# Four-layer graph network: filters, masked cosine attention, gated message update, self and neighbour weights

A Trainium2 kernel in raw Bass, and a series of changes to it. Each change is traced through the code, then its result is given.

The passes use eight PSUM banks of 512 columns, so `BK` is 8, `N` is 4096, and six passes (q = 0 to 5) multiply node features by the transposed adjacency in 64 tiles of 128 by 2048. The sync queue streams tiles through the four-slot ring `raw` (some stay in `kept_tile`), the scalar engine copies each into a float32r high part `aH` (or `onceH`), the vector engine subtracts to get `aL` (or `onceL`), and the tensor engine accumulates three products per tile. Between passes 3 and 4, sixteen super blocks of two row blocks form scores, add the mask, take a softmax with its maximum, transpose and sum. Counting semaphores order the engines: `aH_ready` and `aL_ready` count splits, `aH_used` and `tile_used` count consumed tiles, `m_ready` counts mask chunks, and `tile_landed` and `kept_landed` count loads.

## The inputs

The reference program's inputs, by name, type and shape:

~~~text
x: float32 [4096, 128]
adj: float32 [4096, 4096]
L0_gnn_W1: float32 [128, 128]
L0_gnn_f1: float32 [4096]
L0_gnn_W2: float32 [128, 128]
L0_gnn_f2: float32 [4096]
L1_gnn_beta: float32 [1]
L2_gnn_W_msg: float32 [128, 128]
L2_gnn_b_msg: float32 [128]
L2_gnn_W_ih: float32 [384, 128]
L2_gnn_W_hh: float32 [384, 128]
L2_gnn_b_ih: float32 [384]
L2_gnn_b_hh: float32 [384]
L3_gnn_W_self: float32 [128, 128]
L3_gnn_W_neigh: float32 [128, 128]
~~~

## The kernel

This version passes the check below. Parts that the changes do not touch are left out, as marked.

~~~python
from contextlib import ExitStack
import concourse.bass as bass
from concourse import mybir
ALU = mybir.AluOpType
ACT = mybir.ActivationFunctionType
AX = mybir.AxisListType
F32 = mybir.dt.float32
F32R = mybir.dt.float32r
I32 = mybir.dt.int32
RMAX = bass.bass_isa.ReduceOp.max
D = 128
BANK = 512
BPB = BANK // D
MASK = 1.0e9
COS_EPS = 1e-7
LN_EPS = 1e-5
TINY = 1e-30
PRODUCT_SAFE = 0.7
LOWEST = -3.4028234e38
EARLY = {"f1": None, "f2": None, "W1": D, "W2": D, "ident": D, "bm": 1, "bih": 3, "bhh": 3, "beta": 1}
LATE = {"WmT": D, "WihT": 3 * D, "WhhT": 3 * D, "Ws": D, "Wn": D}
def columns_of(names, NB):
    at, where = 0, {}
    for name, width in names.items():
        where[name] = (at, NB if width is None else width)
        at += where[name][1]
    return where, at
def build(nc, x_rows, adjT, adj, early, late, norms, out):
    N = adj.shape[0]
    NB = N // D
    BK = N // BANK
    HALF = N // 2
    HBK = BK // 2
    TILES = 2 * NB
    RING = 4
    SPLIT_ONCE = (16, NB + 3, NB + 6, NB + 9)
    KEPT = tuple(range(8, TILES, 16))
    CH = 1024
    NCH = N // CH
    NSB = NB // 2
    NBATCH = NB // 2
    LEAD = 4
    SCALE_STEPS = 8
    EARLY_LN = NB - 2 * BPB
    HIGH_BY_DVE = (1, 7, 11, 15)
    X_LOADS = ((0, 1), (1, HBK), (HBK, BK))
    GRU_AT = ((2, 5, 8, 11), (0, 2, 4, 6))
    NORM_AT = ((11, 17), (8, 12))
    HIGH_AT = ((15, 16, 21, 22), (12, 13, 16, 17))
    TURN_AT = (18, 20, 23, 25)
    SELF_AT = (20, 22, 25, 27)
    UNIT_AT, X1_AT = (13, 15, 18, 20), (25, 27)
    X2_LOW_AT = {4: 5, 5: 7, 6: 12, 7: 13}
    EARLY_TILES, FILL_FROM = 4, 6
    EARLY_HIGH = {1: (0, 0), 2: (0, 1), 4: (1, 0), 6: (1, 1), 8: (2, 0), 9: (2, 1), 12: (3, 0), 13: (3, 1)}
    EARLY_LOW = {3: (0, 0), 4: (0, 1), 8: (1, 0), 9: (1, 1), 10: (2, 0), 12: (2, 1), 14: (3, 0)}
    X1_BY_ACT, X2_BY_POOL = 2, 6
    ORDER0 = tuple((r, 2 * h + i) for h in range(2) for r in range(2) for i in range(2))
    early_at, early_width = columns_of(EARLY, NB)
    late_at, late_width = columns_of(LATE, NB)
    def gn(q, t):
        return q * TILES + t
    def is_kept(q, t):
        return q >= 4 and t in KEPT
    def is_split_once(q, t):
        return q < 4 and t in SPLIT_ONCE
# ... lines 67 to 73 left out
    with ExitStack() as ctx:
        def sb(name, shape, dt=F32):
            return ctx.enter_context(nc.sbuf_tensor(name, shape, dt))
# ... lines 77 to 80 left out
        def sem(name):
            return ctx.enter_context(nc.semaphore(name))
# ... lines 83 to 125 left out
        ps = ctx.enter_context(nc.psum_tensor("ps", [D, 8, BANK], F32))
        def p(name, a=0, b=None):
            t, (at, w) = (par, early_at[name]) if name in EARLY else (lpar, late_at[name])
            return t[:, at + a:at + (w if b is None else b)]
        def chunk(t, c):
            return t[:, c * BANK:(c + 1) * BANK]
        def block(t, b):
            return t[:, b * D:(b + 1) * D]
# ... lines 134 to 146 left out
        S_BANKS, PT_BANKS, O_BANK, OT_BANK = (0, 2), (4, 5), 6, 7
# ... lines 148 to 151 left out
        BY_ACT = [k for k in range(NBATCH) if k not in HIGH_BY_DVE]
        def a_tiles(q, t):
            if is_split_once(q, t):
                i = SPLIT_ONCE.index(t)
                return onceH[i][:, :], onceL[i][:, :]
            slot = buf_place[q, t] % 2
            return aH[:, slot, :], aL[:, slot, :]
# ... lines 159 to 162 left out
        def a_source(q, t):
            if is_kept(q, t):
                return kept_tile[KEPT.index(t)]
            return raw[:, ring_place[q, t] % RING, :]
# ... lines 167 to 251 left out
        def wait_bank(eng, q, b):
# ... lines 253 to 255 left out
            else:
                eng.wait_ge(bank_done, (2 * q + h) * (HBK - 1) + j + 1)
        def masks_of_row(sbi, r):
            if sbi == 0:
                return max(n for n, at in enumerate(ORDER0) if at[0] == r) + 1
            return sbi * 2 * NCH + (r + 1) * NCH
# ... lines 262 to 264 left out
        def _(sp):
            adjT_tiles = adjT.rearrange("(b q) (h c) -> h b q c", q=D, h=2)
            adj_rows = adj.rearrange("(b q) c -> b q c", q=D)
            def load_kept(t):
                sp.dma_start(kept_tile[KEPT.index(t)], adjT_tiles[t // NB, t % NB]).then_inc(kept_landed[KEPT.index(t)], 16)
            def load_tile(q, t):
                s = ring_place[q, t]
                if s >= RING and (q, t) not in first_after_rows:
                    sp.wait_ge(aL_ready, splits_with[ring_tiles[s - RING]])
                sp.dma_start(raw[:, s % RING, :], adjT_tiles[t // NB, t % NB]).then_inc(tile_landed[s % RING], 16)
            of_ring = [at for at in ring_tiles if at[0] >= 4]
            first_after_rows = of_ring[:RING]
            last_in_slot = {ring_place[at] % RING: at for at in ring_tiles if at[0] < 4}
            for i, (a, b) in enumerate(X_LOADS):
                cols = slice(a * BANK, b * BANK)
                sp.dma_start(xrow[:, cols], x_rows[:, cols]).then_inc(x_landed[i], 16)
                if i == 0:
                    load_tile(0, 0)
# ... lines 283 to 286 left out
            for q, t in ring_tiles[RING:]:
                if q < 4:
                    load_tile(q, t)
                if (q, t) == (0, NB // 2):
                    sp.dma_start(par[:], early).then_inc(par_landed, 16)
            for h in range(2):
                for r in range(2):
                    sp.wait_ge(aL_ready, splits_with[last_in_slot[2 * r + h]])
                    sp.dma_start(rowbuf[:, r, h * HALF:(h + 1) * HALF],
                                 adj_rows[r, :, h * HALF:(h + 1) * HALF]).then_inc(half_landed[2 * h + r], 16)
            sp.wait_ge(uT_ready, 1)
            sp.dma_start(norms, uT).then_inc(u_written, 16)
            sp.wait_ge(u_written, 16)
            sp.wait_ge(proj_done, 4 * BK)
            sp.wait_ge(unitT_done, BK)
            sp.dma_start(xT[:, 0:N], norms.rearrange("b d -> (b d)").partition_broadcast(D)).then_inc(urow_landed, 16)
            sp.wait_ge(urow_landed, 16)
            for sbi in range(1, NSB):
                for r in range(2):
                    sp.wait_ge(m_ready, masks_of_row(sbi - 1, r))
                    sp.dma_start(rowbuf[:, r, :], adj_rows[sbi * 2 + r]).then_inc(row_landed[r], 16)
            for r in range(2):
                sp.wait_ge(m_ready, masks_of_row(NSB - 1, r))
                for at in first_after_rows[2 * r:2 * r + 2]:
                    load_tile(*at)
            sp.wait_ge(s_ready, NB * NCH)
            for t in KEPT:
                load_kept(t)
            for n, at in enumerate(of_ring[RING:]):
                load_tile(*at)
                if n == 8:
                    sp.wait_ge(pv_done, NSB * NBATCH)
                    sp.dma_start(lpar[:], late).then_inc(late_landed, 16)
            out_blocks = out.rearrange("(b q) d -> q b d", q=D)
            for c in range(BK):
                if c < HBK:
                    sp.wait_ge(last_by_act, c + 1)
                elif c < HBK + 2:
                    sp.wait_ge(last_by_dve, c - HBK + 1)
                elif c == HBK + 2:
                    sp.wait_ge(last_by_act, HBK + 1)
                else:
                    sp.wait_ge(last_by_dve, 3)
                    sp.wait_ge(last_by_act, HBK + 2)
                sp.dma_start(out_blocks[:, c * BPB:(c + 1) * BPB, :],
                             chunk(xrow, c).rearrange("p (b d) -> p b d", d=D)).then_inc(out_written, 16)
            sp.wait_ge(out_written, 16 * BK)
        @block_ctx.gpsimd
        def _(pool):
            def normalise(ln, c):
# ... lines 337 to 339 left out
                ins.then_inc(x_by_pool, 1)
            def low_of_x(split, c):
                pool.wait_ge(yH_ready, split * BK + c + 1)
                pool.wait_ge(yL_ready, split * BK + c)
                pool.tensor_tensor(chunk(yL, c), chunk(xrow, c), chunk(yH, c).bitcast(F32), ALU.subtract).then_inc(yL_ready, 1)
            def stage_unit(sbi, r):
                rb = sbi * 2 + r
                if sbi >= 1:
                    pool.wait_ge(s_ready, masks_of_row(sbi - 1, r))
                if rb > 0:
                    pool.wait_ge(bw_ready, rb)
# ... lines 351 to 356 left out
                pool.wait_ge(bw_step, rb * 3 + 3)
                pool.tensor_tensor(wL[:, r, :], tmp, wH[:, r, :].bitcast(F32), ALU.subtract).then_inc(bw_ready, 1)
            def mask_bias(r, h, nth):
                pool.wait_ge(deg_done, nth)
# ... lines 361 to 365 left out
            pool.wait_ge(unit_by_act, HBK)
            pool.wait_ge(tile_used, 4 * TILES)
            for h in range(2):
                normalise(1, X1_BY_ACT + h)
# ... lines 370 to 392 left out
                    for h in range(2):
                        mask_bias(r, h, (sbi * 2 + r) * 2 + h + 1)
            pool.wait_ge(rstd_ready, 3)
            for c in range(X2_BY_POOL):
                normalise(2, c)
                if c >= 2:
                    low_of_x(5, c - 2)
        @block_ctx.scalar
        def _(act):
            def split_high(q, t, part=None):
                if (q, t) not in splits_with:
                    return
                if not is_kept(q, t):
                    s = ring_place[q, t]
                    act.wait_ge(tile_landed[s % RING], 16 * (s // RING + 1))
                elif q == 4:
                    act.wait_ge(kept_landed[KEPT.index(t)], 16)
                before = a_before(q, t)
                if q == 4 and t < 2:
                    act.wait_ge(pt_ready, (NSB - 1) * NBATCH)
                elif before is not None:
                    act.wait_ge(aH_used, gn(*before) + 1)
                    act.wait_ge(aL_ready, splits_with[before])
                cols = slice(0, HALF) if part is None else slice(part * CH, (part + 1) * CH)
                ins = nc.scalar.activation(a_tiles(q, t)[0][:, cols], a_source(q, t)[:, cols], ACT.Copy)
                if part != 0:
                    ins.then_inc(aH_ready, 1)
            def high(c, src):
                nc.scalar.activation(chunk(yH, c), src, ACT.Copy).then_inc(yH_ready, 1)
            def turned_sums(q, b, func=ACT.Copy):
                wait_bank(act, q, b)
                if q * BK + b >= HBK:
                    act.wait_ge(proj_done, q * BK + b - HBK + 1)
                nc.scalar.activation(turned[b % HBK], ps[:, b, :], func).then_inc(g_ready, 1)
            def high_of_filtered(q, c):
                act.wait_ge(z_ready, q * BK + c + 1)
                act.wait_ge(tile_used, q * TILES + NB + BPB * (c + 1))
                high(c, filtered[c % HBK])
            def high_of_x(ln, c):
# ... lines 432 to 444 left out
            def root(n, lo, hi):
                w = slice(0, 2) if n < 2 else slice(0, 1)
                act.wait_ge(var_ready, n + 1)
                nc.scalar.activation(s2[:, w, lo:hi], s1[:, w, lo:hi], ACT.Sqrt).then_inc(root_ready, 1)
            def degrees(rb, h):
                sbi, r = divmod(rb, 2)
                if sbi == 0:
                    act.wait_ge(half_landed[2 * h + r], 16)
                elif h == 0:
                    act.wait_ge(row_landed[r], 16 * sbi)
                t = rowbuf[:, r, h * HALF:(h + 1) * HALF]
                nc.scalar.activation(t, t, ACT.Copy, accum_out=degp[:, bass.ds(rb, 1), h]).then_inc(deg_done, 1)
            def exponent(rb, slot, c):
                if c == 0:
                    act.wait_ge(max_ready, rb + 1)
                t = rows_of[slot][:, c * CH:(c + 1) * CH]
                nc.scalar.activation(t, t, ACT.Exp, bias=nmax[:, bass.ds(rb, 1)],
                                     accum_out=psums[:, bass.ds(rb, 1), c]).then_inc(exp_done, 1)
            def unit_high(c):
                act.wait_ge(unitT_done, c + 1)
                nc.scalar.activation(chunk(unitH, c), ps[:, c, :], ACT.Copy).then_inc(unitH_ready, 1)
            for t in range(TILES):
                if t == 0:
# ... lines 468 to 484 left out
            for q in (1, 2, 3):
                for t in range(TILES):
# ... lines 487 to 496 left out
                    if q == 3:
# ... lines 498 to 509 left out
                        for c in range(X1_BY_ACT):
                            if u == X1_AT[c]:
                                normalise(c, x_by_act)
                            if u == X1_AT[c] + 3:
                                act.wait_ge(tile_used, gn(3, NB + BPB * (c + 1)))
                                high_of_x(1, c)
            for b in range(HBK, BK):
# ... lines 517 to 525 left out
            act.wait_ge(unormT_done, 1)
            nc.scalar.activation(uT, ps[0:NB, OT_BANK, 0:D], ACT.Copy).then_inc(uT_ready, 1)
            for c in range(HBK, BK):
                unit_high(c)
            degrees(1, 1)
            high_of_x(1, X1_BY_ACT + 1)
            def turned_high(sbi, k):
                n = sbi * NBATCH + k
                act.wait_ge(pt_ready, n + 1)
                if n >= 2:
                    act.wait_ge(pv_done, n - 1)
                nc.scalar.activation(ptH[:, k % 2, :], ps[:, PT_BANKS[k % 2], :], ACT.Copy).then_inc(ptH_ready, 1)
            def o_copy(sbi):
                act.wait_ge(pv_done, sbi * NBATCH + NBATCH)
                nc.scalar.activation(oT[:], ps[:, O_BANK, 0:2 * D], ACT.Copy).then_inc(o_copied, 1)
            def high_after_sums(c):
                act.wait_ge(pv_done, (NSB - 1) * NBATCH + 2 * c + 2)
                high_of_x(2, c)
            def super_block(sbi, parity, more, before):
                nxt = sbi + 1
                first_r0, first_r1 = 2 * NCH + 1 - LEAD, 4 * NCH + 1 - LEAD
                for k in range(NBATCH):
# ... lines 548 to 554 left out
                        exponent(nxt * 2, 2 * (1 - parity), k - first_r0)
                    if k >= first_r1 and more >= 1:
                        exponent(nxt * 2 + 1, 2 * (1 - parity) + 1, k - first_r1)
                    if k in (1, 3) and more >= 1:
                        degrees(nxt * 2 + 1, k // 2)
                    if k in (9, 11) and more == 2:
                        degrees((nxt + 1) * 2, (k - 9) // 2)
                    if more == 1 and k == 2:
                        root(2, 0, EARLY_LN)
                    if more == 0 and k in EARLY_HIGH:
                        t, part = EARLY_HIGH[k]
                        split_high(4, t, part)
                    if more == 0 and k >= 3 and k % 2 == 1 and (k - 3) // 2 < X2_BY_POOL:
                        high_after_sums((k - 3) // 2)
            for r in range(2):
                for c in range(NCH):
                    exponent(r, r, c)
                    if r == 0:
                        high_of_x(1, HBK + c)
                    if r == 1 and c >= 2:
                        degrees(2, c - 2)
            super_block(0, 0, 2, False)
            for sbi in range(1, NSB - 2):
# ... lines 578 to 581 left out
            def x_turned(n, c):
                act.wait_ge(xT_done, n + 1)
                nc.scalar.activation(chunk(xT, c), ps[:, x_bank[n], :], ACT.Copy).then_inc(xT_ready, 1)
            def sums_out(c):
                wait_bank(act, 4, c)
                act.wait_ge(yL_ready, 5 * BK + c + 1)
                nc.scalar.activation(chunk(xrow, c), ps[:, c, :], ACT.Copy).then_inc(g_ready, 1)
            def message(c):
                act.wait_ge(msg_done, c + 1)
# ... lines 591 to 593 left out
            def gates(c):
# ... lines 595 to 601 left out
                if c >= 2:
                    act.wait_ge(gru_ready, c - 1)
                nc.scalar.activation(z_s[c % 2], ps[:, gru_bank[c] + 2, :], ACT.Sigmoid, bias=bsum[:, 1:2]).then_inc(zg_ready, 1)
                nc.scalar.activation(rest_s[c % 2], ps[:, gru_bank[c] + 2, :], ACT.Sigmoid, bias=bsum[:, 2:3],
                                     scale=-1.0).then_inc(rest_ready, 1)
# ... lines 607 to 610 left out
            def high_of_state(c):
                act.wait_ge(tile_used, 4 * TILES + NB + BPB * (c + 1))
                high_of_x(3, c)
            def gru_steps(h, u):
# ... lines 615 to 627 left out
                        c = h * HBK + 2 * g + u - NORM_AT[h][g] - 2
                        act.wait_ge(rstd_ready, 5 + 2 * h + g)
                        normalise(c, x_by_act)
                for i in range(HBK):
                    c = h * HBK + i
                    if u == HIGH_AT[h][i]:
                        high_of_state(c)
                    if u == TURN_AT[i] + 1:
                        x_turned(BK + c, c)
            for t in range(EARLY_TILES, TILES):
                split_high(4, t)
                if t == 6:
                    root(3, EARLY_LN, NB)
                if t in (8, 10):
                    act.wait_ge(rstd_ready, 4)
                    normalise(X2_BY_POOL + (t - 8) // 2, x_by_act)
                if t in (11, 12):
                    high_after_sums(X2_BY_POOL + t - 11)
                if 8 <= t < 8 + 2 * BK and t % 2 == 0:
                    x_turned((t - 8) // 2, (t - 8) // 2)
                if t >= NB:
                    gru_steps(0, t - NB)
            for t in range(TILES):
# ... lines 651 to 654 left out
                if 0 <= u < 2 * HBK and u % 2 == 1:
                    b = u // 2
                    wait_bank(act, 5, b)
                    nc.scalar.activation(gathered[b], ps[:, b, :], ACT.Copy).then_inc(g_ready, 1)
                if u == 18:
                    root(8, 0, NB // 2)
# ... lines 661 to 663 left out
            for b in range(HBK, BK):
                wait_bank(act, 5, b)
                act.wait_ge(proj_done, 4 * BK + b - HBK + 1)
                nc.scalar.activation(gathered[b % HBK], ps[:, b, :], ACT.Copy).then_inc(g_ready, 1)
            root(9, NB // 2, NB)
            act.wait_ge(rstd_ready, 10)
# ... lines 670 to 674 left out
        def _(dve):
            chain = [0]
            chunks_counted = [0]
            def count(ins):
                chain[0] += 1
                ins.then_inc(dve_step, 1)
            def link(ins):
                count(ins)
                dve.wait_ge(dve_step, chain[0])
            def split_low(q, t, part=None):
                if (q, t) not in splits_with:
                    return
                high, low = a_tiles(q, t)
                before = a_before(q, t)
                if q == 4 and t < 2:
                    dve.wait_ge(pt_ready, (NSB - 1) * NBATCH)
                elif before is not None:
                    dve.wait_ge(tile_used, gn(*before) + 1)
                dve.wait_ge(aH_ready, splits_with[q, t])
                cols = slice(0, HALF) if part is None else slice(part * CH, (part + 1) * CH)
                ins = dve.tensor_tensor(low[:, cols], a_source(q, t)[:, cols], high.bitcast(F32)[:, cols], ALU.subtract)
                if part != 0:
                    ins.then_inc(aL_ready, 1)
            def low(split, c, src):
                dve.wait_ge(yH_ready, split * BK + c + 1)
                if c > 0:
                    dve.wait_ge(yL_ready, split * BK + c)
                dve.tensor_tensor(chunk(yL, c), src, chunk(yH, c).bitcast(F32), ALU.subtract).then_inc(yL_ready, 1)
            def filtered_rows(q, b):
                dve.wait_ge(proj_done, q * BK + b + 1)
                n = q * BK + b
                if n >= HBK:
                    dve.wait_ge(yL_ready, BK + n - HBK + 1)
                if q == 1:
                    dve.tensor_copy(filtered[b % HBK], ps[:, b, :]).then_inc(z_ready, 1)
# ... lines 710 to 719 left out
            def scale_step(i, nroot, value, lo, hi):
                norms_too = nroot < 2
                w = slice(0, 2) if norms_too else slice(0, 1)
                raw_m2, m, d, v = s3[:, 1, lo:hi], s3[:, 0, lo:hi], s2[:, 0, lo:hi], s1[:, 0, lo:hi]
                a, r, q = s1[:, w, lo:hi], s2[:, w, lo:hi], s3[:, w, lo:hi]
                if i == 0:
                    dve.wait_ge(stats_ready, value)
                    dve.tensor_tensor(raw_m2, stats[:, lo:hi, 2], stats[:, lo:hi, 5], ALU.add)
                    dve.tensor_tensor(m, stats[:, lo:hi, 1], stats[:, lo:hi, 4], ALU.add)
                    count(dve.tensor_tensor(d, stats[:, lo:hi, 1], stats[:, lo:hi, 4], ALU.subtract))
                    return
                if i == 3:
                    dve.wait_ge(root_ready, nroot + 1)
                else:
                    dve.wait_ge(dve_step, chain[0])
                if i == 1:
                    dve.tensor_scalar(mean[:, lo:hi], m, 0.5, None, ALU.mult)
                    dve.tensor_scalar(v, raw_m2, 1.0 / D, LN_EPS, ALU.mult, ALU.add)
                    count(dve.scalar_tensor_tensor(out=d, in0=d, scalar=0.25, in1=d, op0=ALU.mult, op1=ALU.mult))
                elif i == 2 and norms_too:
                    n2 = s1[:, 1, lo:hi]
                    link(dve.scalar_tensor_tensor(out=n2, in0=d, scalar=float(D), in1=raw_m2, op0=ALU.mult, op1=ALU.add))
                    dve.tensor_scalar(n2, n2, TINY, None, ALU.max)
                    dve.tensor_tensor(v, v, d, ALU.add).then_inc(var_ready, 1)
                elif i == 2:
                    dve.tensor_tensor(v, v, d, ALU.add).then_inc(var_ready, 1)
                elif i == 3:
                    count(dve.reciprocal(q, r))
                elif i == 4:
                    count(dve.tensor_tensor(q, q, a, ALU.mult))
                elif i == 5:
                    count(dve.tensor_tensor(q, q, r, ALU.add))
                elif i == 6:
                    count(dve.tensor_scalar(r, q, 0.5, None, ALU.mult))
                elif i == 7 and norms_too:
                    link(dve.reciprocal(q, r))
                    link(dve.tensor_tensor(unorm[:, lo:hi], s2[:, 0, lo:hi], s3[:, 1, lo:hi], ALU.mult))
                    dve.tensor_scalar(epsu[:, lo:hi], unorm[:, lo:hi], COS_EPS, None, ALU.mult)
                    dve.tensor_copy(rstd[:, lo:hi], s3[:, 0, lo:hi])
                    for to, by in ((shift, 0), (ushift, 1)):
                        ins = dve.scalar_tensor_tensor(out=to[:, lo:hi], in0=mean[:, lo:hi], scalar=-1.0, in1=s3[:, by, lo:hi],
                                                       op0=ALU.mult, op1=ALU.mult)
                    ins.then_inc(rstd_ready, 1)
                elif i == 7:
                    link(dve.reciprocal(rstd[:, lo:hi], r))
                    dve.scalar_tensor_tensor(out=shift[:, lo:hi], in0=mean[:, lo:hi], scalar=-1.0, in1=rstd[:, lo:hi],
                                             op0=ALU.mult, op1=ALU.mult).then_inc(rstd_ready, 1)
# ... lines 767 to 826 left out
            def mask_chunk(sbi, m):
                r, c = mask_order(sbi, m)
                rb, n = sbi * 2 + r, sbi * 2 * NCH + m
                row = rows_of[2 * (sbi % 2) + r]
                with dve.If(small_norms > 0):
                    dve.wait_ge(s_ready, n + 1)
                    dve.wait_ge(urow_landed, 16)
                    corr = row[:, c * CH:(c + 1) * CH]
                    dve.tensor_scalar(corr, xT[:, c * CH:(c + 1) * CH], epsu[:, rb:rb + 1], 1.0, ALU.mult, ALU.add)
                    dve.drain()
                    dve.reciprocal(corr, corr)
                    dve.drain()
                    dve.tensor_tensor(S2[m % 2], S2[m % 2], corr, ALU.mult)
                    dve.drain()
                dve.wait_ge(s_ready, n + 1)
                if sbi == 0 and m % 2 == 0:
                    dve.wait_ge(bias_ready, m // 2 + 1)
                elif c in (0, NCH // 2):
                    dve.wait_ge(bias_ready, rb * 2 + c // (NCH // 2) + 1)
                dve.tensor_tensor_reduce(row[:, c * CH:(c + 1) * CH], S2[m % 2], rowbuf[:, r, c * CH:(c + 1) * CH],
                                         1.0, LOWEST, ALU.add, ALU.max, cmax[:, r, c:c + 1]).then_inc(m_ready, 1)
                if c == NCH - 1:
                    dve.wait_ge(m_ready, n + 1)
                    dve.tensor_reduce(nmax[:, rb:rb + 1], cmax[:, r, :], AX.X, ALU.max, negate=True).then_inc(max_ready, 1)
            def turned_low(sbi, k):
# ... lines 852 to 860 left out
                dve.tensor_tensor(ptL[:, k % 2, :], ps[:, PT_BANKS[k % 2], :], ptH[:, k % 2, :].bitcast(F32),
                                  ALU.subtract).then_inc(ptL_ready, 1)
            def o_rows(sbi):
                rows = bass.ds(sbi * 2, 2)
                dve.wait_ge(o_turned, sbi + 1)
                dve.tensor_reduce(rsum[:], psums[:, rows, :], AX.X, ALU.add).then_inc(o_step, 1)
                dve.wait_ge(o_step, sbi * 2 + 1)
                dve.reciprocal(rsum[:], rsum[:]).then_inc(o_step, 1)
                dve.wait_ge(o_step, sbi * 2 + 2)
                for r in range(2):
                    b = sbi * 2 + r
                    t = xrow[:, bass.ts(b, D)]
                    ins = dve.scalar_tensor_tensor(out=t, in0=ps[:, OT_BANK, r * D:(r + 1) * D], scalar=rsum[:, r:r + 1],
                                                   in1=t, op0=ALU.mult, op1=ALU.add)
                ins.then_inc(o_done, 1)
            def o_stats(sbi):
                dve.wait_ge(o_done, sbi + 1)
                for r in range(2):
                    b = sbi * 2 + r
                    dve.bn_stats(stats[:, bass.ds(b, 1), :], xrow[:, bass.ts(b, D)]).then_inc(stats_ready, 1)
            def super_block(sbi, more, before):
                for k in range(NBATCH):
# ... lines 883 to 889 left out
                        o_rows(sbi - 1)
                    if k == 9 and before:
                        o_stats(sbi - 1)
                    if more == 1 and k == 0:
                        for i in range(3):
                            scale_step(i, 2, BK + EARLY_LN, 0, EARLY_LN)
                    if more == 1 and k == 4:
                        for i in range(3, SCALE_STEPS):
                            scale_step(i, 2, BK + EARLY_LN, 0, EARLY_LN)
                    if more == 0 and k in EARLY_LOW:
                        t, part = EARLY_LOW[k]
                        split_low(4, t, part)
            for m in range(2 * NCH):
                mask_chunk(0, m)
                if m < HBK:
                    unit_low(HBK + m)
            mask_chunk(1, 0)
            super_block(0, 2, False)
            for sbi in range(1, NSB - 2):
                super_block(sbi, 2, True)
            super_block(NSB - 2, 1, True)
# ... lines 911 to 913 left out
                dve.wait_ge(r_ready, c + 1)
                dve.wait_ge(hn_done, c + 1)
                dve.scalar_tensor_tensor(out=narg, in0=ps[:, gru_bank[c] + 3, :], scalar=p("bhh", 2, 3), in1=r_s[c % 2],
                                         op0=ALU.add, op1=ALU.mult).then_inc(hn_used, 1)
                dve.wait_ge(hn_used, c + 1)
                dve.wait_ge(in_done, c + 1)
                dve.tensor_tensor(narg, narg, ps[:, gru_bank[c], :], ALU.add).then_inc(narg_ready, 1)
            def gru_mix(c):
                ng, zg = n_s[c % 2], z_s[c % 2]
                dve.wait_ge(zg_ready, c + 1)
                dve.scalar_tensor_tensor(out=zg, in0=zg, scalar=1.0, in1=chunk(xT, c), op0=ALU.add,
                                         op1=ALU.mult).then_inc(carried_ready, 1)
                dve.wait_ge(rest_ready, c + 1)
                dve.wait_ge(n_ready, c + 1)
                dve.tensor_tensor(ng, ng, rest_s[c % 2], ALU.mult).then_inc(mix_step, 1)
                dve.wait_ge(mix_step, c + 1)
                dve.wait_ge(carried_ready, c + 1)
                dve.tensor_tensor(ng, ng, zg, ALU.add).then_inc(gru_ready, 1)
            def gru_rows(c):
# ... lines 933 to 935 left out
            def residual(c):
                dve.wait_ge(self_done, c + 1)
                dve.wait_ge(yL_ready, 6 * BK + c + 1)
                t = chunk(xrow, c)
                dve.tensor_tensor(t, t, ps[:, self_bank[c], :], ALU.add).then_inc(sum_ready, 1)
# ... lines 941 to 954 left out
                for g in range(2):
                    lo, hi = (h * HBK + 2 * g) * BPB, (h * HBK + 2 * g + 2) * BPB
                    value = BK + NB + h * HBK + 2 * g + 2
                    if u == NORM_AT[h][g] - 1:
                        for i in range(3):
                            scale_step(i, 4 + 2 * h + g, value, lo, hi)
                    if u == NORM_AT[h][g] + 1:
                        for i in range(3, SCALE_STEPS):
                            scale_step(i, 4 + 2 * h + g, value, lo, hi)
            split_low(4, EARLY_TILES - 1, 1)
            for t in range(EARLY_TILES, TILES):
                split_low(4, t)
                if t == 4:
                    o_rows(NSB - 1)
                if t == 5:
                    o_stats(NSB - 1)
                    for i in range(3):
                        scale_step(i, 3, BK + NB, EARLY_LN, NB)
                if t == 6:
                    for i in range(3, SCALE_STEPS):
                        scale_step(i, 3, BK + NB, EARLY_LN, NB)
                for c, at in X2_LOW_AT.items():
                    if t == at:
                        low(5, c, chunk(xrow, c))
                if t == 15:
                    link(dve.tensor_tensor(bsum[:, 0:2], p("bih", 0, 2), p("bhh", 0, 2), ALU.add))
                    dve.tensor_scalar(bsum[:, 2:3], bsum[:, 1:2], -1.0, None, ALU.mult)
                    link(dve.tensor_reduce(rdeg[:], degp[:], AX.X, ALU.add))
# ... lines 983 to 1017 left out
                scale_step(i, 9, 3 * BK + NB, NB // 2, NB)
            dve.wait_ge(rstd_ready, 10)
            for c in (HBK, HBK + 1, BK - 1):
                for b in range(c * BPB, min((c + 1) * BPB, NB - 2)):
                    t = block(xrow, b)
                    ins = dve.tensor_scalar(t, t, mean[:, b:b + 1], rstd[:, b:b + 1], ALU.subtract, ALU.mult)
                ins.then_inc(last_by_dve, 1)
        @block_ctx.tensor
        def _(pe):
            def tile_part(q, t, part):
                h, k = divmod(t, NB)
                split = q if q < 4 else q + 1
                high, low = a_tiles(q, t)
                banks = [ps[:, h * HBK + j, :] for j in range(HBK)]
                cols = [slice(j * BANK, (j + 1) * BANK) for j in range(HBK)]
                if part == 0:
                    if h == 0 and k % BPB == 0:
                        pe.wait_ge(yL_ready, split * BK + k // BPB + 1)
                    if k == 0 and q >= 1:
                        banks_free(q, h)
                    if (q, t) in splits_with:
                        pe.wait_ge(aH_ready, splits_with[q, t])
                    for b, c in zip(banks, cols):
                        pe.matmul(b, block(yH, k), high[:, c], start=(k == 0), stop=False)
                elif part == 1:
                    for b, c in zip(banks, cols):
                        ins = pe.matmul(b, block(yL, k), high[:, c], start=False, stop=False)
                    ins.then_inc(aH_used, 1)
                else:
                    if (q, t) in splits_with:
                        pe.wait_ge(aL_ready, splits_with[q, t])
                    for b, c in zip(banks, cols):
                        ins = pe.matmul(b, block(yH, k), low[:, c], start=False, stop=(k == NB - 1))
                        if k == NB - 1 and c.stop < HALF:
                            ins.then_inc(bank_done, 1)
                    ins.then_inc(tile_used, 1)
            def tile(q, t):
                for part in range(3):
                    tile_part(q, t, part)
            def banks_free(q, h):
                if q < 4:
                    pe.wait_ge(z_ready, (q - 1) * BK + (h + 1) * HBK)
                elif q == 4 and h == 0:
                    pe.wait_ge(m_ready, NB * NCH)
                elif q == 4:
                    pe.wait_ge(xT_ready, BK)
                    pe.wait_ge(o_done, NSB)
                else:
                    pe.wait_ge(sum_ready, (h + 1) * HBK)
                    pe.wait_ge(t_ready, BK + (h + 1) * HBK)
# ... lines 1068 to 1097 left out
            def scores(sbi, q):
                m, j = divmod(q, CH // BANK)
                r, c = mask_order(sbi, m)
                if j == 0:
                    if c == 0:
                        pe.wait_ge(bw_ready, sbi * 2 + (r + 1))
                    if sbi * 2 * NCH + m >= 2:
                        pe.wait_ge(m_ready, sbi * (2 * NCH) + (m - 1))
                if sbi == 0:
                    pe.wait_ge(unitL_ready, c * (CH // BANK) + j + 1)
                o = ps[:, S_BANKS[m % 2] + j, :]
                col = slice(c * CH + j * BANK, c * CH + (j + 1) * BANK)
                pe.matmul(o, wH[:, r, :], unitH[:, col], start=True, stop=False)
                pe.matmul(o, wH[:, r, :], unitL[:, col], start=False, stop=False)
                ins = pe.matmul(o, wL[:, r, :], unitH[:, col], start=False, stop=True)
                if j == CH // BANK - 1:
                    ins.then_inc(s_ready, 1)
            def turn_batch(sbi, k, first):
                n = sbi * NBATCH + k
                if k % (NBATCH // NCH) == 0:
                    pe.wait_ge(exp_done, sbi * (2 * NCH) + (NCH + k // (NBATCH // NCH) + 1))
                if not first:
                    pe.wait_ge(ptL_ready, n - 1)
# ... lines 1121 to 1126 left out
            def sum_batch(sbi, k, before):
                n = sbi * NBATCH + k
                if k == 0 and before:
                    pe.wait_ge(o_copied, sbi)
                pe.wait_ge(ptL_ready, n + 1)
                if not before and k % 2 == 0:
                    pe.wait_ge(yL_ready, 4 * BK + k // 2 + 1)
                o = ps[:, O_BANK, 0:2 * D]
                for a in range(2):
                    j = 2 * k + a
                    jc, cols = slice(j * D, (j + 1) * D), slice(a * 2 * D, (a + 1) * 2 * D)
                    pe.matmul(o, yH[:, jc], ptH[:, k % 2, cols], start=(j == 0), stop=False)
                    pe.matmul(o, yH[:, jc], ptL[:, k % 2, cols], start=False, stop=False)
                    ins = pe.matmul(o, yL[:, jc], ptH[:, k % 2, cols], start=False, stop=(j == NB - 1))
                ins.then_inc(pv_done, 1)
            def turn_sums(sbi, first):
                pe.wait_ge(o_copied, sbi + 1)
                if first:
                    pe.wait_ge(uT_ready, 1)
                else:
                    pe.wait_ge(o_done, sbi)
                for r in range(2):
                    ins = pe.transpose(ps[:, OT_BANK, r * D:(r + 1) * D], oT[:, r * D:(r + 1) * D], ident)
                ins.then_inc(o_turned, 1)
            def super_block(sbi, more, before, second=False):
                for k in range(NBATCH):
                    turn_batch(sbi, k, not before and k < 2)
                    if k < NBATCH - LEAD and more >= 1:
                        scores(sbi + 1, k + LEAD)
                    if k >= NBATCH - LEAD and more == 2:
                        scores(sbi + 2, k - NBATCH + LEAD)
                    if more == 0 and k >= FILL_FROM:
                        tile_part(4, *divmod(k - FILL_FROM, 3))
                    if k >= 1:
                        sum_batch(sbi, k - 1, before)
                    if k == 2 and before:
                        turn_sums(sbi - 1, second)
                sum_batch(sbi, NBATCH - 1, before)
            for q in range(HBK):
                project(3, HBK + q, None)
                scores(0, q)
            pe.wait_ge(umax_ready, 1)
# ... lines 1169 to 1189 left out
            def turn_chunk(n, c):
                pe.wait_ge(*x_done(n // BK + 2, c))
                if n >= 2:
                    pe.wait_ge(xT_ready, n - 1)
                if n >= BK:
                    pe.wait_ge(narg_ready, (c // HBK + 1) * HBK)
                    pe.wait_ge(r_ready, (c // HBK + 1) * HBK)
                for i in range(BPB):
                    ins = pe.transpose(ps[:, x_bank[n], i * D:(i + 1) * D], block(xrow, c * BPB + i), ident)
                ins.then_inc(xT_done, 1)
# ... lines 1200 to 1207 left out
            R, Z, NG = (slice(i * D, (i + 1) * D) for i in range(3))
            def gates(c):
# ... lines 1210 to 1215 left out
                if c >= 1:
                    pe.wait_ge(zg_ready, c)
                gate(b + 2, Z, Z, c).then_inc(zg_done, 1)
                if c >= 1:
# ... lines 1220 to 1228 left out
            def own_share(c):
                pe.wait_ge(xT_ready, BK + c + 1)
                pe.wait_ge(zg_ready, (c // HBK + 1) * HBK)
                pe.wait_ge(t_ready, BK + (c // HBK + 1) * HBK)
                if c % HBK >= 2:
# ... lines 1234 to 1248 left out
                    if u == TURN_AT[i]:
                        turn_chunk(BK + c, c)
                    if u == SELF_AT[i]:
                        own_share(c)
            def last_share(b):
                pe.wait_ge(g_ready, 5 * BK + b + 1)
                for i in range(BPB):
                    ins = pe.matmul(ps[:, b, i * D:(i + 1) * D], gathered[b % HBK][:, i * D:(i + 1) * D], p("Wn"), start=True, stop=True)
                ins.then_inc(proj_done, 1)
            for part in range(1, 3):
                tile_part(4, EARLY_TILES - 1, part)
            for t in range(EARLY_TILES, TILES):
                tile(4, t)
                if t == 4:
                    turn_sums(NSB - 1, False)
                if 6 <= t < 6 + 2 * BK and t % 2 == 0:
                    turn_chunk((t - 6) // 2, (t - 6) // 2)
                if t == NB:
                    pe.wait_ge(late_landed, 16)
                if t >= NB:
                    gru_steps(0, t - NB)
            for t in range(TILES):
                tile(5, t)
# ... lines 1272 to 1278 left out
NAMES = ("x_rows", "adjT", "adj", "early", "late")
def kernel(x, adj, L0_gnn_W1, L0_gnn_f1, L0_gnn_W2, L0_gnn_f2, L1_gnn_beta, L2_gnn_W_msg, L2_gnn_b_msg, L2_gnn_W_ih,
# ... lines 1281 to 1285 left out
    N = x.shape[0]
    NB = N // D
# ... lines 1288 to 1301 left out
    args = [nc.dram_tensor(n, arrays[n].shape, F32, kind="ExternalInput").ap() for n in NAMES]
    out = nc.dram_tensor("out", (N, D), F32, kind="ExternalOutput").ap()
    norms = nc.dram_tensor("norms", (N // D, D), F32, kind="Internal").ap()
# ... lines 1305 to 1308 left out
~~~

## The check

Each version is built for the chip and then run in the instruction-level simulator with its race detector on. The run must end, and the outputs must be finite and agree with the reference within bounds. A version can fail by a data race (a PSUM bank conflict among them), a semaphore race, a deadlock, NaN or inf, wrong values, a read of memory that it has not written, or a refusal by the build. The simulator fills memory that was never written with NaN and refuses most reads of bytes that still belong to an earlier tile.

## Change 1, to the kernel above

~~~diff
--- before.py
+++ after.py
@@ -961,16 +961,15 @@
                     if u == NORM_AT[h][g] + 1:
                         for i in range(3, SCALE_STEPS):
                             scale_step(i, 4 + 2 * h + g, value, lo, hi)
-            split_low(4, EARLY_TILES - 1, 1)
-            for t in range(EARLY_TILES, TILES):
+            for t in range(2, TILES):
                 split_low(4, t)
-                if t == 4:
+                if t == 2:
                     o_rows(NSB - 1)
-                if t == 5:
+                if t == 3:
                     o_stats(NSB - 1)
                     for i in range(3):
                         scale_step(i, 3, BK + NB, EARLY_LN, NB)
-                if t == 6:
+                if t == 5:
                     for i in range(3, SCALE_STEPS):
                         scale_step(i, 3, BK + NB, EARLY_LN, NB)
                 for c, at in X2_LOW_AT.items():
~~~

The vector engine's final loop of split_low(4, t) now starts at tile 2, replacing the separate second half of tile 3, and o_rows, o_stats and the later scale_step calls move to earlier tiles. Two things are to be checked: whether aL_ready rises exactly once per tile given the splits in EARLY_LOW, and whether turn_sums(NSB - 1) can run without a split_low that follows o_rows(NSB - 1).

`EARLY_LOW` already splits both parts of tiles 0, 1 and 2 and part 0 of tile 3 in the last super block, and `if part != 0` raises `aL_ready` for tile 2 at k = 12. From then SP may refill tile 2's slot of `raw`: tile 6 lies four ring places later, and its `load_tile` waits only for `aL_ready` at `splits_with[4, 2]`. The new loop calls `split_low(4, 2)` again over all 2048 columns of that slot. Its `aH_ready` wait shows only that tile 2 had landed; no line holds tile 6's DMA until this second read ends. The read of `raw` races with that write, and `aL_ready` runs one ahead.

`o_rows(NSB - 1)` now waits for `o_turned` at 16 after four pass-4 increments of `aL_ready`. `turn_sums(NSB - 1)` still follows `tile(4, 4)`, which needs five, and the fifth comes after `o_rows`, so the two engines would also wait in a circle. The race is met first, because the repeated `split_low(4, 2)` precedes `o_rows` in the vector engine's program.

Verdict: it fails with a data race.

Result: the version failed with a data race.

~~~text
RaceCondition: Single-core race (core 0)
READ(raw) without proper synchronization with prior op WRITE(raw) that updates tile_landed2 to 1008, but this READ only waited on tile_landed2 >= 992. The prior op is SDMA packets on HWDGE queue of SP (qSPDynamicHW) engines 0,1,2,3,4,5,6,7,8,9,10,11,12,13,14,15 (#294 on engine 0).
Prior Instruction I-645 :  SP DMACopy wait:S[aL_ready]>=247 out=[dt.float32@raw_set+4096:[[8192, 128], [1, 2048]]] in=[dt.float32@adjT_set+3145728:[[4096, 128], [1, 2048]]] queue=qSPDynamicHW mode=Copy oob_is_err=True cce_op=AluOpType.bypass single_packet=False ant_dge_precooked=True  update:S[tile_landed2]+=16
[cut]
~~~

## Change 2, to the kernel above

This one passes the check and is taken as given; a later change starts from it.

~~~diff
--- before.py
+++ after.py
@@ -34,7 +34,7 @@
     TILES = 2 * NB
     RING = 4
     SPLIT_ONCE = (16, NB + 3, NB + 6, NB + 9)
-    KEPT = tuple(range(8, TILES, 16))
+    KEPT = tuple(range(0, TILES, 16))
     CH = 1024
     NCH = N // CH
     NSB = NB // 2
@@ -50,10 +50,7 @@
     TURN_AT = (18, 20, 23, 25)
     SELF_AT = (20, 22, 25, 27)
     UNIT_AT, X1_AT = (13, 15, 18, 20), (25, 27)
-    X2_LOW_AT = {4: 5, 5: 7, 6: 12, 7: 13}
-    EARLY_TILES, FILL_FROM = 4, 6
-    EARLY_HIGH = {1: (0, 0), 2: (0, 1), 4: (1, 0), 6: (1, 1), 8: (2, 0), 9: (2, 1), 12: (3, 0), 13: (3, 1)}
-    EARLY_LOW = {3: (0, 0), 4: (0, 1), 8: (1, 0), 9: (1, 1), 10: (2, 0), 12: (2, 1), 14: (3, 0)}
+    X2_LOW_AT = {4: 4, 5: 6, 6: 12, 7: 13}
     X1_BY_ACT, X2_BY_POOL = 2, 6
     ORDER0 = tuple((r, 2 * h + i) for h in range(2) for r in range(2) for i in range(2))
     early_at, early_width = columns_of(EARLY, NB)
@@ -305,12 +302,12 @@
                 for r in range(2):
                     sp.wait_ge(m_ready, masks_of_row(sbi - 1, r))
                     sp.dma_start(rowbuf[:, r, :], adj_rows[sbi * 2 + r]).then_inc(row_landed[r], 16)
-            for r in range(2):
-                sp.wait_ge(m_ready, masks_of_row(NSB - 1, r))
-                for at in first_after_rows[2 * r:2 * r + 2]:
-                    load_tile(*at)
             sp.wait_ge(s_ready, NB * NCH)
-            for t in KEPT:
+            load_kept(0)
+            sp.wait_ge(m_ready, NB * NCH)
+            for at in first_after_rows:
+                load_tile(*at)
+            for t in KEPT[1:]:
                 load_kept(t)
             for n, at in enumerate(of_ring[RING:]):
                 load_tile(*at)
@@ -561,11 +558,10 @@
                         degrees((nxt + 1) * 2, (k - 9) // 2)
                     if more == 1 and k == 2:
                         root(2, 0, EARLY_LN)
-                    if more == 0 and k in EARLY_HIGH:
-                        t, part = EARLY_HIGH[k]
-                        split_high(4, t, part)
-                    if more == 0 and k >= 3 and k % 2 == 1 and (k - 3) // 2 < X2_BY_POOL:
-                        high_after_sums((k - 3) // 2)
+                    if more == 0 and k in (8, 10):
+                        split_high(4, (k - 8) // 2)
+                    if more == 0 and k >= 5 and k % 2 == 1:
+                        high_after_sums((k - 5) // 2)
             for r in range(2):
                 for c in range(NCH):
                     exponent(r, r, c)
@@ -634,9 +630,9 @@
                         high_of_state(c)
                     if u == TURN_AT[i] + 1:
                         x_turned(BK + c, c)
-            for t in range(EARLY_TILES, TILES):
+            for t in range(2, TILES):
                 split_high(4, t)
-                if t == 6:
+                if t == 5:
                     root(3, EARLY_LN, NB)
                 if t in (8, 10):
                     act.wait_ge(rstd_ready, 4)
@@ -681,7 +677,7 @@
             def link(ins):
                 count(ins)
                 dve.wait_ge(dve_step, chain[0])
-            def split_low(q, t, part=None):
+            def split_low(q, t):
                 if (q, t) not in splits_with:
                     return
                 high, low = a_tiles(q, t)
@@ -691,10 +687,7 @@
                 elif before is not None:
                     dve.wait_ge(tile_used, gn(*before) + 1)
                 dve.wait_ge(aH_ready, splits_with[q, t])
-                cols = slice(0, HALF) if part is None else slice(part * CH, (part + 1) * CH)
-                ins = dve.tensor_tensor(low[:, cols], a_source(q, t)[:, cols], high.bitcast(F32)[:, cols], ALU.subtract)
-                if part != 0:
-                    ins.then_inc(aL_ready, 1)
+                dve.tensor_tensor(low, a_source(q, t), high.bitcast(F32), ALU.subtract).then_inc(aL_ready, 1)
             def low(split, c, src):
                 dve.wait_ge(yH_ready, split * BK + c + 1)
                 if c > 0:
@@ -896,9 +889,8 @@
                     if more == 1 and k == 4:
                         for i in range(3, SCALE_STEPS):
                             scale_step(i, 2, BK + EARLY_LN, 0, EARLY_LN)
-                    if more == 0 and k in EARLY_LOW:
-                        t, part = EARLY_LOW[k]
-                        split_low(4, t, part)
+                    if more == 0 and k in (9, 12):
+                        split_low(4, (k - 9) // 3)
             for m in range(2 * NCH):
                 mask_chunk(0, m)
                 if m < HBK:
@@ -961,16 +953,15 @@
                     if u == NORM_AT[h][g] + 1:
                         for i in range(3, SCALE_STEPS):
                             scale_step(i, 4 + 2 * h + g, value, lo, hi)
-            split_low(4, EARLY_TILES - 1, 1)
-            for t in range(EARLY_TILES, TILES):
+            for t in range(2, TILES):
                 split_low(4, t)
-                if t == 4:
+                if t == 2:
                     o_rows(NSB - 1)
-                if t == 5:
+                if t == 3:
                     o_stats(NSB - 1)
                     for i in range(3):
                         scale_step(i, 3, BK + NB, EARLY_LN, NB)
-                if t == 6:
+                if t == 5:
                     for i in range(3, SCALE_STEPS):
                         scale_step(i, 3, BK + NB, EARLY_LN, NB)
                 for c, at in X2_LOW_AT.items():
@@ -1155,8 +1146,6 @@
                         scores(sbi + 1, k + LEAD)
                     if k >= NBATCH - LEAD and more == 2:
                         scores(sbi + 2, k - NBATCH + LEAD)
-                    if more == 0 and k >= FILL_FROM:
-                        tile_part(4, *divmod(k - FILL_FROM, 3))
                     if k >= 1:
                         sum_batch(sbi, k - 1, before)
                     if k == 2 and before:
@@ -1255,11 +1244,9 @@
                 for i in range(BPB):
                     ins = pe.matmul(ps[:, b, i * D:(i + 1) * D], gathered[b % HBK][:, i * D:(i + 1) * D], p("Wn"), start=True, stop=True)
                 ins.then_inc(proj_done, 1)
-            for part in range(1, 3):
-                tile_part(4, EARLY_TILES - 1, part)
-            for t in range(EARLY_TILES, TILES):
+            for t in range(TILES):
                 tile(4, t)
-                if t == 4:
+                if t == 1:
                     turn_sums(NSB - 1, False)
                 if 6 <= t < 6 + 2 * BK and t % 2 == 0:
                     turn_chunk((t - 6) // 2, (t - 6) // 2)
~~~

## Change 3, on top of change 2

This one passes the check and is taken as given; later changes start from it.

~~~diff
--- before.py
+++ after.py
@@ -1015,36 +1015,30 @@
                 ins.then_inc(last_by_dve, 1)
         @block_ctx.tensor
         def _(pe):
-            def tile_part(q, t, part):
+            def tile(q, t):
                 h, k = divmod(t, NB)
                 split = q if q < 4 else q + 1
                 high, low = a_tiles(q, t)
                 banks = [ps[:, h * HBK + j, :] for j in range(HBK)]
                 cols = [slice(j * BANK, (j + 1) * BANK) for j in range(HBK)]
-                if part == 0:
-                    if h == 0 and k % BPB == 0:
-                        pe.wait_ge(yL_ready, split * BK + k // BPB + 1)
-                    if k == 0 and q >= 1:
-                        banks_free(q, h)
-                    if (q, t) in splits_with:
-                        pe.wait_ge(aH_ready, splits_with[q, t])
-                    for b, c in zip(banks, cols):
-                        pe.matmul(b, block(yH, k), high[:, c], start=(k == 0), stop=False)
-                elif part == 1:
-                    for b, c in zip(banks, cols):
-                        ins = pe.matmul(b, block(yL, k), high[:, c], start=False, stop=False)
-                    ins.then_inc(aH_used, 1)
-                else:
-                    if (q, t) in splits_with:
-                        pe.wait_ge(aL_ready, splits_with[q, t])
-                    for b, c in zip(banks, cols):
-                        ins = pe.matmul(b, block(yH, k), low[:, c], start=False, stop=(k == NB - 1))
-                        if k == NB - 1 and c.stop < HALF:
-                            ins.then_inc(bank_done, 1)
-                    ins.then_inc(tile_used, 1)
-            def tile(q, t):
-                for part in range(3):
-                    tile_part(q, t, part)
+                if h == 0 and k % BPB == 0:
+                    pe.wait_ge(yL_ready, split * BK + k // BPB + 1)
+                if k == 0 and q >= 1:
+                    banks_free(q, h)
+                if (q, t) in splits_with:
+                    pe.wait_ge(aH_ready, splits_with[q, t])
+                for b, c in zip(banks, cols):
+                    pe.matmul(b, block(yH, k), high[:, c], start=(k == 0), stop=False)
+                for b, c in zip(banks, cols):
+                    ins = pe.matmul(b, block(yL, k), high[:, c], start=False, stop=False)
+                ins.then_inc(aH_used, 1)
+                if (q, t) in splits_with:
+                    pe.wait_ge(aL_ready, splits_with[q, t])
+                for b, c in zip(banks, cols):
+                    ins = pe.matmul(b, block(yH, k), low[:, c], start=False, stop=(k == NB - 1))
+                    if k == NB - 1 and c.stop < HALF:
+                        ins.then_inc(bank_done, 1)
+                ins.then_inc(tile_used, 1)
             def banks_free(q, h):
                 if q < 4:
                     pe.wait_ge(z_ready, (q - 1) * BK + (h + 1) * HBK)
~~~

## Change 4, on top of change 3

~~~diff
--- before.py
+++ after.py
@@ -50,7 +50,10 @@
     TURN_AT = (18, 20, 23, 25)
     SELF_AT = (20, 22, 25, 27)
     UNIT_AT, X1_AT = (13, 15, 18, 20), (25, 27)
-    X2_LOW_AT = {4: 4, 5: 6, 6: 12, 7: 13}
+    X2_LOW_AT = {4: 5, 5: 7, 6: 12, 7: 13}
+    EARLY_TILES, FILL_FROM = 4, 6
+    EARLY_HIGH = {1: (0, 0), 2: (0, 1), 4: (1, 0), 6: (1, 1), 8: (2, 0), 9: (2, 1), 12: (3, 0), 13: (3, 1)}
+    EARLY_LOW = {3: (0, 0), 4: (0, 1), 8: (1, 0), 9: (1, 1), 10: (2, 0), 12: (2, 1), 14: (3, 0)}
     X1_BY_ACT, X2_BY_POOL = 2, 6
     ORDER0 = tuple((r, 2 * h + i) for h in range(2) for r in range(2) for i in range(2))
     early_at, early_width = columns_of(EARLY, NB)
@@ -302,12 +305,12 @@
                 for r in range(2):
                     sp.wait_ge(m_ready, masks_of_row(sbi - 1, r))
                     sp.dma_start(rowbuf[:, r, :], adj_rows[sbi * 2 + r]).then_inc(row_landed[r], 16)
+            for r in range(2):
+                sp.wait_ge(m_ready, masks_of_row(NSB - 1, r))
+                for at in first_after_rows[2 * r:2 * r + 2]:
+                    load_tile(*at)
             sp.wait_ge(s_ready, NB * NCH)
-            load_kept(0)
-            sp.wait_ge(m_ready, NB * NCH)
-            for at in first_after_rows:
-                load_tile(*at)
-            for t in KEPT[1:]:
+            for t in KEPT:
                 load_kept(t)
             for n, at in enumerate(of_ring[RING:]):
                 load_tile(*at)
@@ -396,7 +399,7 @@
                     low_of_x(5, c - 2)
         @block_ctx.scalar
         def _(act):
-            def split_high(q, t, part=None):
+            def split_high(q, t):
                 if (q, t) not in splits_with:
                     return
                 if not is_kept(q, t):
@@ -410,10 +413,7 @@
                 elif before is not None:
                     act.wait_ge(aH_used, gn(*before) + 1)
                     act.wait_ge(aL_ready, splits_with[before])
-                cols = slice(0, HALF) if part is None else slice(part * CH, (part + 1) * CH)
-                ins = nc.scalar.activation(a_tiles(q, t)[0][:, cols], a_source(q, t)[:, cols], ACT.Copy)
-                if part != 0:
-                    ins.then_inc(aH_ready, 1)
+                nc.scalar.activation(a_tiles(q, t)[0], a_source(q, t), ACT.Copy).then_inc(aH_ready, 1)
             def high(c, src):
                 nc.scalar.activation(chunk(yH, c), src, ACT.Copy).then_inc(yH_ready, 1)
             def turned_sums(q, b, func=ACT.Copy):
~~~

The change loads first_after_rows row by row before all KEPT tiles, moves two X2_LOW_AT entries later, adds the EARLY constants, and makes split_high copy whole tiles. Two things are to be checked: whether each pair in first_after_rows lands only in the rowbuf row whose masks were awaited, and whether load_kept(0) and the yL chunks arrive for their readers without a circular wait.

SP gates the DMA into half h of `rowbuf` row r on `last_in_slot[2 * r + h]`, so row r corresponds to ring slots 2r and 2r + 1. Earlier passes put 64 tiles in the ring, or 60 without the four `SPLIT_ONCE` ones, all multiples of four. With tile 0 kept, `first_after_rows` is tiles 1 to 4 in slots 0 to 3. Tiles 1 and 2 follow `m_ready` at 15 * 8 + 4 = 124, the end of row 0's masks, and tiles 3 and 4 follow 128. Each pair overwrites only a row already consumed.

`load_kept(0)` needs `m_ready` and `s_ready` at 128. Super block 15's first transpose waits `exp_done` at 125, hence row 31's maximum, hence all 128 masks and scores, so the load is released before ACT reaches k = 8. `low(5, 4)` and `low(5, 5)` move to t = 5 and 7, with `yH_ready` 45 and 46 raised by ACT at k = 13 and 15. Their readers, `tile(4, 16)` and `tile(4, 20)`, come later, and the vector engine awaits neither at those steps. The new `EARLY` constants are unread, and `split_high` covers the same 2048 columns.

Verdict: it passes the check.

Result: the version passed the check.

## Change 5, on top of change 3

~~~diff
--- before.py
+++ after.py
@@ -302,12 +302,12 @@
                 for r in range(2):
                     sp.wait_ge(m_ready, masks_of_row(sbi - 1, r))
                     sp.dma_start(rowbuf[:, r, :], adj_rows[sbi * 2 + r]).then_inc(row_landed[r], 16)
+            for r in range(2):
+                sp.wait_ge(m_ready, masks_of_row(NSB - 1, r))
+                for at in first_after_rows[2 * r:2 * r + 2]:
+                    load_tile(*at)
             sp.wait_ge(s_ready, NB * NCH)
-            load_kept(0)
-            sp.wait_ge(m_ready, NB * NCH)
-            for at in first_after_rows:
-                load_tile(*at)
-            for t in KEPT[1:]:
+            for t in KEPT:
                 load_kept(t)
             for n, at in enumerate(of_ring[RING:]):
                 load_tile(*at)
@@ -410,10 +410,7 @@
                 elif before is not None:
                     act.wait_ge(aH_used, gn(*before) + 1)
                     act.wait_ge(aL_ready, splits_with[before])
-                cols = slice(0, HALF) if part is None else slice(part * CH, (part + 1) * CH)
-                ins = nc.scalar.activation(a_tiles(q, t)[0][:, cols], a_source(q, t)[:, cols], ACT.Copy)
-                if part != 0:
-                    ins.then_inc(aH_ready, 1)
+                nc.scalar.activation(a_tiles(q, t)[0], a_source(q, t), ACT.Copy).then_inc(aH_ready, 1)
             def high(c, src):
                 nc.scalar.activation(chunk(yH, c), src, ACT.Copy).then_inc(yH_ready, 1)
             def turned_sums(q, b, func=ACT.Copy):
@@ -912,7 +909,6 @@
                 dve.tensor_tensor(narg, narg, ps[:, gru_bank[c], :], ALU.add).then_inc(narg_ready, 1)
             def gru_mix(c):
                 ng, zg = n_s[c % 2], z_s[c % 2]
-                dve.wait_ge(zg_ready, c + 1)
                 dve.scalar_tensor_tensor(out=zg, in0=zg, scalar=1.0, in1=chunk(xT, c), op0=ALU.add,
                                          op1=ALU.mult).then_inc(carried_ready, 1)
                 dve.wait_ge(rest_ready, c + 1)
~~~

The change loads first_after_rows row by row before all KEPT tiles, makes split_high copy whole tiles, and removes the zg_ready wait from gru_mix. Two things are to be checked: whether each pair in first_after_rows overwrites only the rowbuf row whose masks were awaited, and whether another wait orders the sigmoid's write of z_s[c % 2] before gru_mix reads and overwrites it.

`masks_of_row(NSB - 1, r)` is 124 for row 0 and 128 for row 1. `first_after_rows` holds four tiles in slots 0 to 3, and row r of `rowbuf` goes with slots 2r and 2r + 1, as the `last_in_slot[2 * r + h]` waits show. Each pair therefore overwrites a row whose masks are counted, and the kept loads still follow `s_ready` at 128. This place holds.

ACT writes `z_s[c % 2]` with the sigmoid that raises `zg_ready`. In `gru_mix` the first vector instruction has `zg = z_s[c % 2]` as both `in0` and `out`, and the removed line was its only wait. The `rest_ready` and `n_ready` waits stand after that instruction, and `carried_ready` is raised by it. The function printed before it waits `r_ready`, `hn_done`, `hn_used` and `in_done`, which count `r_s`, matmul results and the vector engine's own `narg`, not the write of `z_s`.

The engines run separate streams, so for c = 0 the vector engine can read `z_s[0]` while the sigmoid is pending, and the sigmoid can later overwrite the product. Read and write of `z_s` are unordered, a data race on a chip as well.

Verdict: it fails with a data race.

Result: the version failed with a data race.

~~~text
RaceCondition: Single-core race (core 0)
READ(scratch_62) without proper synchronization with prior op WRITE(scratch_62) which is Activation instruction #826, but this READ is only synchronized with Activation instructions through #825.
Prior Instruction I-3703 : ACT Activation wait:S[zg_done]>=1 out=[dt.float32@scratch_62_set+2048:[[7168, 128], [1, 512]]] in=[dt.float32@ps_set+1024:[[4096, 128], [1, 512]], dt.float32@bsum_set+1:[[3, 128], [1, 1]], 1, 0] func=ActivationFunctionType.Sigmoid  update:S[zg_ready]++1
[cut]
~~~
